# A change to a kernel

A Trainium2 kernel in raw Bass. Each change is traced through the code before it is run; then its result is given, and at the end why.

## The inputs

From the reference program:

~~~python
kernel_name = 'mk_dlrm_tower_d1_rec_r8_7775a5'
~~~

The reference program's inputs, by name, type and shape:

~~~text
r_dense_features: float32 [512, 128]
ids: int32 [512, 26]
tbl_0: float32 [125000, 128]
tbl_1: float32 [12500, 128]
tbl_2: float32 [12500, 128]
tbl_3: float32 [12500, 128]
tbl_4: float32 [1250, 128]
tbl_5: float32 [1250, 128]
tbl_6: float32 [1250, 128]
tbl_7: float32 [1250, 128]
tbl_8: float32 [1000, 128]
tbl_9: float32 [12500, 128]
tbl_10: float32 [1000, 128]
tbl_11: float32 [1000, 128]
tbl_12: float32 [1000, 128]
tbl_13: float32 [1250, 128]
tbl_14: float32 [12500, 128]
tbl_15: float32 [1250, 128]
tbl_16: float32 [1000, 128]
tbl_17: float32 [1250, 128]
tbl_18: float32 [1250, 128]
tbl_19: float32 [12500, 128]
tbl_20: float32 [12500, 128]
tbl_21: float32 [12500, 128]
tbl_22: float32 [1000, 128]
tbl_23: float32 [1000, 128]
tbl_24: float32 [1000, 128]
tbl_25: float32 [1000, 128]
W_top1: float32 [607, 512]
b_top1: float32 [512]
W_top2: float32 [512, 256]
b_top2: float32 [256]
W_top3: float32 [256, 1]
~~~

## The kernel

This version passes the check below.

~~~python
import concourse.bass as bass
from concourse import mybir
from contextlib import ExitStack
BATCH = 512
DIM = 128
TABLES = 26
FEATS = TABLES + 1
ROWS = 128
TILES = BATCH // ROWS
HID1, HID2 = 512, 256
PAIRS = FEATS * (FEATS - 1) // 2
PICKED = [8, 10, 11, 12, 16, 22]
PICKS = len(PICKED)
PICK_VOCAB = 1000
PICK_CHUNKS = 8
PICK_PARTS = PICK_VOCAB // PICK_CHUNKS
PIECES = 2
GATHERED = [i for i in range(TABLES) if i not in PICKED]
FIXED = 1 + PICKS
SLOTS = [0] + [i + 1 for i in PICKED] + [i + 1 for i in GATHERED]
RING = 4
GROUP_SIZES = [4, 4, 3, 3, 2, 2, 1, 1]
GROUPS = [range(sum(GROUP_SIZES[:g]), sum(GROUP_SIZES[:g + 1])) for g in range(len(GROUP_SIZES))]
PAIR_ROWS = FEATS - 1
BUNCH = 16
BUNCHES = ROWS // BUNCH
USES = len(GROUPS) + BUNCHES
assert sum(GROUP_SIZES) == len(GATHERED) and USES % RING == 0 and len(GROUPS) % RING == 0
WD_AT = 2
GROUPS_AFTER_PICK = [(), (0,), (1,), (2,), (3,), (4, 5, 6, 7)]
QUADS, QUAD = 4, 32
CHUNKS = -(-PAIR_ROWS // QUADS)
FREE = QUAD - PAIR_ROWS
DENSE_CHUNKS = 6
DENSE_LINES, DENSE_REST = divmod(DIM, DENSE_CHUNKS)
DENSE_BLOCKS = [(FREE * j, QUAD * j + PAIR_ROWS, min(FREE, DENSE_LINES - FREE * j), DENSE_CHUNKS)
                for j in range(QUADS)]
DENSE_BLOCKS.append((DENSE_LINES, QUAD * (QUADS - 1) + PAIR_ROWS + DENSE_LINES % FREE, 1, DENSE_REST))
H1_TILES = HID1 // 128
H2_TILES = HID2 // 128
def dlrm_tower(nc, dense_t, ids, ids_picked, tables, w_dense, w_pairs, b1, w2, b2, w3, w_sum, out):
    fp32 = mybir.dt.float32
    fp32r = mybir.dt.float32r
    i32 = mybir.dt.int32
    ALU = mybir.AluOpType
    ACT = mybir.ActivationFunctionType
    ctx = ExitStack()
    with ctx:
        def sb(name, shape, dt=fp32):
            return ctx.enter_context(nc.sbuf_tensor(name, shape, dt))
        def bank(name):
            return ctx.enter_context(nc.psum_tensor(name, [128, 512], fp32))
        def sem(name):
            return ctx.enter_context(nc.semaphore(name))
        idx = sb("idx", [ROWS, TILES, TABLES], i32)
        emb = sb("emb", [ROWS, len(GATHERED), DIM])
        fixedT = sb("fixedT", [DIM, FIXED, BATCH])
        embT = sb("embT", [DIM, ROWS, FEATS])
        pick_ids = sb("pick_ids", [PICK_PARTS, PICKS, BATCH], i32)
        vocab = sb("vocab", [PICK_PARTS, PICK_CHUNKS])
        one_hot = [sb(f"one_hot{b}", [PICK_PARTS, PICK_CHUNKS, BATCH], fp32r) for b in range(2)]
        table = sb("table", [PICK_PARTS, PICKS, PICK_CHUNKS * DIM])
        high = [sb(f"high{b}", [PICK_PARTS, PICK_CHUNKS * DIM], fp32r) for b in range(2)]
        low = [sb(f"low{b}", [PICK_PARTS, PICK_CHUNKS * DIM], fp32r) for b in range(2)]
        z = sb("z", [128, CHUNKS, ROWS])
        h1 = sb("h1", [128, H1_TILES, ROWS])
        h2 = sb("h2", [128, H2_TILES, ROWS])
        y = sb("y", [1, BATCH])
        wd_in2 = sb("wd_in2", [DIM, 2, HID1])
        wd_sb = sb("wd_sb", [DIM, HID1])
        wp_sb = sb("wp_sb", [128, CHUNKS, HID1])
        w2_sb = sb("w2_sb", [128, H1_TILES, HID2])
        w3_sb = sb("w3_sb", [128, H2_TILES])
        b1_sb = sb("b1_sb", [128, H1_TILES])
        b2_sb = sb("b2_sb", [128, H2_TILES])
        ident = sb("ident", [128, 128])
        ring = [bank(f"ring{b}") for b in range(RING)]
        ps_h1 = [bank(f"ps_h1{b}") for b in range(2)]
        ps_h2 = [bank(f"ps_h2{m}") for m in range(H2_TILES)]
        ps_y = ps_h2[0][0:1, ROWS:2 * ROWS]
        ps_pick = ps_h2
        idx0_in = sem("idx0_in")
        idx_in = sem("idx_in")
        dense_in = sem("dense_in")
        pick_ids_in = [sem(f"pick_ids_in{i}") for i in range(PICKS)]
        table_in = [sem(f"table_in{i}") for i in range(PICKS)]
        gathered = [sem(f"gathered{g}") for g in range(len(GROUPS))]
        wd_in = sem("wd_in")
        wp_in = sem("wp_in")
        w2_in = sem("w2_in")
        b1_in = sem("b1_in")
        b2_in = sem("b2_in")
        w3_in = sem("w3_in")
        ident_clear = sem("ident_clear")
        ident_ready = sem("ident_ready")
        vocab_ready = sem("vocab_ready")
        z_clear = sem("z_clear")
        wd_ready = sem("wd_ready")
        high_ready = sem("high_ready")
        low_ready = sem("low_ready")
        one_hot_ready = sem("one_hot_ready")
        picked = sem("picked")
        dense_row_in = sem("dense_row_in")
        pick_out = sem("pick_out")
        w_sum_out = sem("w_sum_out")
        w_sum_in = sem("w_sum_in")
        fixed_placed = sem("fixed_placed")
        first_placed = sem("first_placed")
        filled = sem("filled")
        emptied = [sem(f"emptied{b}") for b in range(RING)]
        h1_sum = sem("h1_sum")
        h1_ready = [sem(f"h1_ready{b}") for b in range(2)]
        h2_sum = sem("h2_sum")
        h2_ready = [sem(f"h2_ready{k}") for k in range(H2_TILES)]
        y_sum = sem("y_sum")
        y_ready = sem("y_ready")
        out_done = sem("out_done")
        block = ctx.enter_context(nc.Block())
        def group_use(t, g):
            return t * USES + g
        def bunch_use(t, i):
            return t * USES + len(GROUPS) + i
        def copy_group(eng, copy, t, g):
            eng.wait_ge(filled, group_use(t, g) + 1)
            k = len(GROUPS[g])
            src = ring[g % RING][:, 0:k * ROWS].rearrange("p (f s) -> p s f", f=k)
            first = FIXED + GROUPS[g][0]
            copy(embT[:, :, first:first + k], src).then_inc(emptied[g % RING], 1)
        def copy_bunch(eng, copy, t, i):
            eng.wait_ge(filled, bunch_use(t, i) + 1)
            src = ring[i % RING][0:PAIR_ROWS, 0:BUNCH * PAIR_ROWS].rearrange("p (s g) -> p g s", g=PAIR_ROWS)
            for j in range(QUADS):
                cols = src[:, j::QUADS, :]
                last = copy(z[QUAD * j:QUAD * j + PAIR_ROWS, 0:cols.shape[1], i * BUNCH:(i + 1) * BUNCH], cols)
            last.then_inc(emptied[i % RING], 1)
        @block.sync
        def _(sp):
            def blocks(rows):
                for first, part, lines, chunks in DENSE_BLOCKS:
                    dims = rows[first * DENSE_CHUNKS:first * DENSE_CHUNKS + lines * chunks, :]
                    yield part, lines, chunks, dims.rearrange("(i q) n -> i q n", q=chunks)
            def dense_rows(columns):
                for part, lines, chunks, src in blocks(dense_t[:, columns]):
                    sp.dma_start(z[part:part + lines, 0:chunks, :], src).then_inc(dense_row_in, 16)
            ids_v = ids.rearrange("(t p) f -> p t f", p=ROWS)
            sp.dma_start(idx[:, 0, :], ids_v[:, 0, :]).then_inc(idx0_in, 16)
            sp.dma_start(fixedT[:, 0, :], dense_t).then_inc(dense_in, 16)
            for i in range(1, PICKS):
                if i >= 2:
                    sp.wait_ge(high_ready, i - 1)
                if i == WD_AT:
                    sp.dma_start(wd_in2[:, :, :], w_dense).then_inc(wd_in, 16)
                sp.dma_start(pick_ids[:, i, :], ids_picked[i:i + 1, :].to_broadcast([PICK_PARTS, BATCH])
                             ).then_inc(pick_ids_in[i], 16)
                sp.dma_start(table[:, i, :], tables[PICKED[i]].rearrange("(p c) d -> p (c d)", c=PICK_CHUNKS)
                             ).then_inc(table_in[i], 16)
            sp.dma_start(idx[:, 1:TILES, :], ids_v[:, 1:TILES, :]).then_inc(idx_in, 16)
            sp.wait_ge(wd_ready, 1)
            sp.dma_start(w_sum, wd_sb[:, :]).then_inc(w_sum_out, 16)
            sp.wait_ge(high_ready, PICKS - 1)
            sp.dma_start(wp_sb[:, :, :], w_pairs).then_inc(wp_in, 16)
            sp.wait_ge(z_clear, 1)
            dense_rows(slice(0, ROWS))
            sp.dma_start(b1_sb[:, :], b1).then_inc(b1_in, 16)
            sp.dma_start(b2_sb[:, :], b2).then_inc(b2_in, 16)
            sp.dma_start(w3_sb[:, :], w3).then_inc(w3_in, 16)
            sp.dma_start(w2_sb[:, :, :], w2.rearrange("(k p) n -> p k n", p=128)).then_inc(w2_in, 16)
            sp.wait_ge(wp_in, 16)
            sp.wait_ge(w_sum_out, 16)
            for part, lines, chunks, src in blocks(w_sum):
                sp.dma_start(wp_sb[part:part + lines, 0:chunks, :], src).then_inc(w_sum_in, 16)
            with sp.Fori(1, TILES) as t:
                sp.wait_ge(h1_sum, t * 2)
                dense_rows(bass.ds(t * ROWS, ROWS))
            sp.wait_ge(y_ready, TILES)
            sp.dma_start(out.rearrange("b o -> o b"), y[:, :]).then_inc(out_done, 16)
            sp.wait_ge(out_done, 16)
        @block.gpsimd
        def _(pool):
            nc.gpsimd.memset(ident[:, :], 0.0).then_inc(ident_clear, 1)
            nc.gpsimd.iota(vocab[:, :], [[1, PICK_CHUNKS]], base=0, channel_multiplier=PICK_CHUNKS,
                           allow_small_or_imprecise_dtypes=True).then_inc(vocab_ready, 1)
            pool.wait_ge(ident_clear, 1)
            nc.gpsimd.affine_select(out=ident[:, :], in_=ident[:, :], compare_op=ALU.not_equal, fill=1.0,
                                    base=0, pattern=[[-1, 128]], channel_multiplier=1).then_inc(ident_ready, 1)
            nc.gpsimd.memset(z[:, :, :], 0.0).then_inc(z_clear, 1)
            pool.wait_ge(idx0_in, 16)
            for t in range(TILES):
                if t == 1:
                    pool.wait_ge(idx_in, 16)
                for g, feats in enumerate(GROUPS):
                    if t:
                        pool.wait_ge(filled, group_use(t - 1, g) + 1)
                    for k in feats:
                        i = GATHERED[k]
                        pool.indirect_dma_start(emb[:, k, :], None, tables[i],
                                                bass.IndirectOffsetOnAxis(idx[:, t, i:i + 1], 0)
                                                ).then_inc(gathered[g], 16)
        @block.tensor
        def _(pe):
            def transpose_group(t, g):
                if not (isinstance(t, int) and t == 0):
                    pe.wait_ge(gathered[g], (t + 1) * (16 * len(GROUPS[g])))
                    pe.wait_ge(emptied[g % RING], t * (USES // RING) + g // RING)
                else:
                    pe.wait_ge(gathered[g], 16 * len(GROUPS[g]))
                    if g >= RING:
                        pe.wait_ge(emptied[g % RING], g // RING)
                for n, k in enumerate(GROUPS[g]):
                    last = nc.tensor.transpose(ring[g % RING][:, n * ROWS:(n + 1) * ROWS], emb[:, k, :], ident[:, :])
                last.then_inc(filled, 1)
            def pick_table(i):
                pe.wait_ge(high_ready, i + 1)
                if i >= 2:
                    pe.wait_ge(pick_out, i - 1)
                for n, part in enumerate((high[i % 2], low[i % 2])):
                    if n:
                        pe.wait_ge(low_ready, i + 1)
                    for c in range(PICK_CHUNKS):
                        if n == 0:
                            pe.wait_ge(one_hot_ready, i * PICK_CHUNKS + c + 1)
                        last = nc.tensor.matmul(ps_pick[i % 2][:, :], part[:, c * DIM:(c + 1) * DIM],
                                                one_hot[i % 2][:, c, :], start=(c == 0 and n == 0),
                                                stop=(c == PICK_CHUNKS - 1 and n == 1))
                last.then_inc(picked, 1)
            def pair_products(t):
                pe.wait_ge(fixed_placed, t + 1)
                pe.wait_ge(first_placed, 1)
                for b in range(RING):
                    pe.wait_ge(emptied[b], bunch_use(t, b) // RING if isinstance(t, int)
                               else t * (USES // RING) + len(GROUPS) // RING)
                for i in range(BUNCHES):
                    if i >= RING:
                        pe.wait_ge(emptied[i % RING], t * (USES // RING) + (len(GROUPS) + i) // RING)
                    for n in range(BUNCH):
                        s = i * BUNCH + n
                        last = nc.tensor.matmul(ring[i % RING][0:PAIR_ROWS, n * PAIR_ROWS:(n + 1) * PAIR_ROWS],
                                                embT[:, s, 0:PAIR_ROWS], embT[:, s, 1:FEATS], start=True, stop=True)
                    last.then_inc(filled, 1)
            def h1_out(n):
                return ps_h1[n // 2][:, (n % 2) * ROWS:(n % 2 + 1) * ROWS]
            def layer1(t):
                for b in range(RING):
                    pe.wait_ge(emptied[b], (t + 1) * (USES // RING))
                pe.wait_ge(w_sum_in, 16 * len(DENSE_BLOCKS))
                pe.wait_ge(dense_row_in, (t + 1) * (16 * len(DENSE_BLOCKS)))
                for n in range(H1_TILES):
                    for q in range(CHUNKS):
                        last = nc.tensor.matmul(h1_out(n), wp_sb[:, q, n * 128:(n + 1) * 128], z[:, q, :],
                                                start=(q == 0 and n % 2 == 0), stop=(q == CHUNKS - 1), skip_group_check=True)
                    if n % 2:
                        last.then_inc(h1_sum, 1)
            def layer2(t):
                pe.wait_ge(w2_in, 16)
                for b in range(2):
                    pe.wait_ge(h1_ready[b], t + 1)
                    for m in range(H2_TILES):
                        for k in (2 * b, 2 * b + 1):
                            last = nc.tensor.matmul(ps_h2[m][:, 0:ROWS], w2_sb[:, k, m * 128:(m + 1) * 128],
                                                    h1[:, k, :], start=(k == 0), stop=(k == H1_TILES - 1))
                        if b:
                            last.then_inc(h2_sum, 1)
            def layer3(t):
                pe.wait_ge(w3_in, 16)
                for k in range(H2_TILES):
                    pe.wait_ge(h2_ready[k], t + 1)
                    last = nc.tensor.matmul(ps_y, w3_sb[:, k:k + 1], h2[:, k, :],
                                            start=(k == 0), stop=(k == H2_TILES - 1))
                last.then_inc(y_sum, 1)
            pe.wait_ge(ident_ready, 1)
            for i in range(PICKS):
                pick_table(i)
                for g in GROUPS_AFTER_PICK[i]:
                    transpose_group(0, g)
            with pe.Fori(0, TILES - 1) as t:
                pair_products(t)
                for g in (0, 1):
                    transpose_group(t + 1, g)
                layer1(t)
                for g in (2, 3):
                    transpose_group(t + 1, g)
                layer2(t)
                for g in (4, 5, 6, 7):
                    transpose_group(t + 1, g)
                layer3(t)
            pair_products(TILES - 1)
            layer1(TILES - 1)
            layer2(TILES - 1)
            layer3(TILES - 1)
        @block.vector
        def _(dve):
            dve.wait_ge(vocab_ready, 1)
            for i in range(PICKS):
                if i == WD_AT + 1:
                    dve.wait_ge(wd_in, 16)
                    nc.vector.tensor_tensor(wd_sb[:, :], wd_in2[:, 0, :], wd_in2[:, 1, :],
                                            ALU.add).then_inc(wd_ready, 1)
                dve.wait_ge(pick_ids_in[i], 16)
                if i >= 2:
                    dve.wait_ge(picked, i - 1)
                for c in range(PICK_CHUNKS):
                    nc.vector.tensor_scalar(one_hot[i % 2][:, c, :], pick_ids[:, i, :], vocab[:, c:c + 1], None,
                                            ALU.is_equal).then_inc(one_hot_ready, 1)
                dve.wait_ge(high_ready, i + 1)
                nc.vector.tensor_tensor(low[i % 2][:, :], table[:, i, :], high[i % 2][:, :].bitcast(fp32),
                                        ALU.subtract).then_inc(low_ready, 1)
            dve.wait_ge(z_clear, 1)
            dve.wait_ge(b1_in, 16)
            dve.wait_ge(b2_in, 16)
            def activate_h1(t):
                dve.wait_ge(h1_sum, t * 2 + 1)
                for n in (0, 1):
                    last = nc.vector.tensor_scalar(h1[:, n, :], ps_h1[0][:, n * ROWS:(n + 1) * ROWS],
                                                   b1_sb[:, n:n + 1], 0.0, ALU.add, ALU.max)
                last.then_inc(h1_ready[0], 1)
            def activate_h2(t):
                dve.wait_ge(h2_sum, t * H2_TILES + 1)
                nc.vector.tensor_scalar(h2[:, 0, :], ps_h2[0][:, 0:ROWS], b2_sb[:, 0:1], 0.0,
                                        ALU.add, ALU.max).then_inc(h2_ready[0], 1)
            def keep_y(t):
                dve.wait_ge(y_sum, t + 1)
                to = y[:, bass.ds(t * ROWS, ROWS)]
                nc.vector.tensor_copy(to, ps_y).then_inc(y_ready, 1)
            with dve.Fori(0, TILES - 1) as t:
                for i in range(0, BUNCHES, 2):
                    copy_bunch(dve, nc.vector.tensor_copy, t, i)
                copy_group(dve, nc.vector.tensor_copy, t + 1, 0)
                activate_h1(t)
                copy_group(dve, nc.vector.tensor_copy, t + 1, 2)
                activate_h2(t)
                copy_group(dve, nc.vector.tensor_copy, t + 1, 4)
                copy_group(dve, nc.vector.tensor_copy, t + 1, 6)
                keep_y(t)
            for i in range(0, BUNCHES, 2):
                copy_bunch(dve, nc.vector.tensor_copy, TILES - 1, i)
            activate_h1(TILES - 1)
            activate_h2(TILES - 1)
            keep_y(TILES - 1)
        @block.scalar
        def _(act):
            act.dma_start(pick_ids[:, 0, :], ids_picked[0:1, :].to_broadcast([PICK_PARTS, BATCH])
                          ).then_inc(pick_ids_in[0], 16)
            act.dma_start(table[:, 0, :], tables[PICKED[0]].rearrange("(p c) d -> p (c d)", c=PICK_CHUNKS)
                          ).then_inc(table_in[0], 16)
            def copy_pick(i):
                act.wait_ge(picked, i + 1)
                nc.scalar.copy(fixedT[:, 1 + i, :], ps_pick[i % 2][:, :]).then_inc(pick_out, 1)
            def place_fixed(t):
                nc.scalar.copy(embT[:, :, 0:FIXED],
                               fixedT[:, :, bass.ds(t * ROWS, ROWS)].rearrange("p f s -> p s f")
                               ).then_inc(fixed_placed, 1)
            for i in range(PICKS):
                act.wait_ge(table_in[i], 16)
                if i >= 2:
                    act.wait_ge(picked, i - 1)
                nc.scalar.copy(high[i % 2][:, :], table[:, i, :]).then_inc(high_ready, 1)
                if i >= 1:
                    copy_pick(i - 1)
                    for g in GROUPS_AFTER_PICK[i - 1]:
                        copy_group(act, nc.scalar.copy, 0, g)
            act.wait_ge(pick_out, PICKS - 1)
            act.wait_ge(dense_in, 16)
            nc.scalar.copy(embT[:, :, 0:PICKS], fixedT[:, 0:PICKS, 0:ROWS].rearrange("p f s -> p s f")
                           ).then_inc(first_placed, 1)
            act.wait_ge(picked, PICKS)
            nc.scalar.copy(embT[:, :, PICKS], ps_pick[(PICKS - 1) % 2][:, 0:ROWS]).then_inc(fixed_placed, 1)
            for g in GROUPS_AFTER_PICK[PICKS - 1]:
                copy_group(act, nc.scalar.copy, 0, g)
            copy_pick(PICKS - 1)
            act.wait_ge(pick_out, PICKS)
            act.wait_ge(z_clear, 1)
            act.wait_ge(b1_in, 16)
            act.wait_ge(b2_in, 16)
            def activate_h1(t):
                act.wait_ge(h1_sum, t * 2 + 2)
                for n in (2, 3):
                    last = nc.scalar.activation(h1[:, n, :], ps_h1[1][:, (n - 2) * ROWS:(n - 1) * ROWS],
                                                ACT.Relu, bias=b1_sb[:, n:n + 1])
                last.then_inc(h1_ready[1], 1)
            def activate_h2(t):
                act.wait_ge(h2_sum, t * H2_TILES + 2)
                nc.scalar.activation(h2[:, 1, :], ps_h2[1][:, 0:ROWS], ACT.Relu,
                                     bias=b2_sb[:, 1:2]).then_inc(h2_ready[1], 1)
            with act.Fori(0, TILES - 1) as t:
                for i in range(1, BUNCHES, 2):
                    copy_bunch(act, nc.scalar.copy, t, i)
                act.wait_ge(filled, group_use(t + 1, 0) + 1)
                place_fixed(t + 1)
                copy_group(act, nc.scalar.copy, t + 1, 1)
                activate_h1(t)
                copy_group(act, nc.scalar.copy, t + 1, 3)
                activate_h2(t)
                copy_group(act, nc.scalar.copy, t + 1, 5)
                copy_group(act, nc.scalar.copy, t + 1, 7)
            for i in range(1, BUNCHES, 2):
                copy_bunch(act, nc.scalar.copy, TILES - 1, i)
            activate_h1(TILES - 1)
            activate_h2(TILES - 1)
def lay_out(inputs):
    import numpy as np
    arrays = {"dense_t": np.asarray(inputs["r_dense_features"]).T, "ids": inputs["ids"]}
    arrays["ids_picked"] = np.asarray(inputs["ids"])[:, PICKED].T
    for i in range(TABLES):
        arrays[f"tbl_{i}"] = inputs[f"tbl_{i}"]
    w1 = np.asarray(inputs["W_top1"])
    arrays["w_dense"] = np.stack([w1[:DIM], w1[DIM + PAIRS:]], axis=1)
    w_pairs = np.zeros((128, CHUNKS, HID1), w1.dtype)
    row = DIM
    for a in range(FEATS):
        for b in range(a + 1, FEATS):
            f, g = sorted((SLOTS.index(a), SLOTS.index(b)))
            q, j = divmod(g - 1, QUADS)
            w_pairs[QUAD * j + f, q] = w1[row]
            row += 1
    arrays["w_pairs"] = w_pairs
    arrays["b1"] = np.asarray(inputs["b_top1"]).reshape(H1_TILES, 128).T
    arrays["w2"] = inputs["W_top2"]
    arrays["b2"] = np.asarray(inputs["b_top2"]).reshape(H2_TILES, 128).T
    arrays["w3"] = np.asarray(inputs["W_top3"]).reshape(H2_TILES, 128).T
    return {name: np.ascontiguousarray(a) for name, a in arrays.items()}
def kernel(**inputs):
    import concourse.bacc as _bacc
    from concourse import mybir as _mybir
    from concourse.bass_utils import run_bass_kernel_spmd as _run
    nc = _bacc.Bacc("TRN2", target_bir_lowering=False, num_devices=1)
    arrays = lay_out(inputs)
    ap = {name: nc.dram_tensor(f"in_{name}", a.shape, _mybir.dt.from_np(a.dtype), kind="ExternalInput").ap()
          for name, a in arrays.items()}
    out = nc.dram_tensor("out_y", (BATCH, 1), _mybir.dt.float32, kind="ExternalOutput").ap()
    w_sum = nc.dram_tensor("w_sum", (DIM, HID1), _mybir.dt.float32, kind="Internal").ap()
    dlrm_tower(nc, ap["dense_t"], ap["ids"], ap["ids_picked"], [ap[f"tbl_{i}"] for i in range(TABLES)], ap["w_dense"], ap["w_pairs"],
               ap["b1"], ap["w2"], ap["b2"], ap["w3"], w_sum, out)
    r = _run(nc, [{f"in_{name}": a for name, a in arrays.items()}], core_ids=[0])
    return r.results[0]["out_y"]
~~~

## The check

Each version is built for the chip and then run in the instruction-level simulator with its race detector on. The run must end, and the outputs must be finite and agree with the reference within bounds. A version can fail by a data race, a semaphore race, a deadlock, NaN or inf, wrong values, a read of memory that it has not written, or a refusal by the build. The simulator fills memory that was never written with NaN and refuses most reads of bytes that still belong to an earlier tile.

## Change 1, to the kernel above

~~~diff
--- before.py
+++ after.py
@@ -9,7 +9,8 @@
 TILES = BATCH // ROWS
 HID1, HID2 = 512, 256
 PAIRS = FEATS * (FEATS - 1) // 2
-PICKED = [8, 10, 11, 12, 16, 22]
+TABLE_BUFS = 3
+PICKED = [8, 10, 11, 12, 16, 22, 23]
 PICKS = len(PICKED)
 PICK_VOCAB = 1000
 PICK_CHUNKS = 8
@@ -19,26 +20,28 @@
 FIXED = 1 + PICKS
 SLOTS = [0] + [i + 1 for i in PICKED] + [i + 1 for i in GATHERED]
 RING = 4
-GROUP_SIZES = [4, 4, 3, 3, 2, 2, 1, 1]
+GROUP_SIZES = [4, 3, 3, 3, 2, 2, 1, 1]
 GROUPS = [range(sum(GROUP_SIZES[:g]), sum(GROUP_SIZES[:g + 1])) for g in range(len(GROUP_SIZES))]
-PAIR_ROWS = FEATS - 1
 BUNCH = 16
 BUNCHES = ROWS // BUNCH
 USES = len(GROUPS) + BUNCHES
 assert sum(GROUP_SIZES) == len(GATHERED) and USES % RING == 0 and len(GROUPS) % RING == 0
 WD_AT = 2
-GROUPS_AFTER_PICK = [(), (0,), (1,), (2,), (3,), (4, 5, 6, 7)]
+EARLY, LATE = range(0, 4), range(4, 8)
+GROUPS_AFTER_PICK = [(), (0,), (1,), (2,), (3,4), (5,), (6, 7)]
+SPAN = (FEATS - 1) // 2
+ROUND_CHUNKS = 3
+ROUND_COLS = FEATS // ROUND_CHUNKS
+ROUND_ROWS = ROUND_COLS * SPAN
+PITCH = FEATS + SPAN
+assert FEATS % 2 and ROUND_CHUNKS * ROUND_COLS == FEATS
+STAGE_PARTS = [(0, SPAN + 1, 0, SPAN, 0), (SPAN + 1, FEATS, 1, FEATS - 1, SPAN + 1), (0, SPAN, SPAN + 1, FEATS, FEATS)]
 QUADS, QUAD = 4, 32
-CHUNKS = -(-PAIR_ROWS // QUADS)
-FREE = QUAD - PAIR_ROWS
-DENSE_CHUNKS = 6
-DENSE_LINES, DENSE_REST = divmod(DIM, DENSE_CHUNKS)
-DENSE_BLOCKS = [(FREE * j, QUAD * j + PAIR_ROWS, min(FREE, DENSE_LINES - FREE * j), DENSE_CHUNKS)
-                for j in range(QUADS)]
-DENSE_BLOCKS.append((DENSE_LINES, QUAD * (QUADS - 1) + PAIR_ROWS + DENSE_LINES % FREE, 1, DENSE_REST))
+PAIR_ROWS = FEATS - 1
+QUAD_CHUNKS = -(-PAIR_ROWS // QUADS)
 H1_TILES = HID1 // 128
 H2_TILES = HID2 // 128
-def dlrm_tower(nc, dense_t, ids, ids_picked, tables, w_dense, w_pairs, b1, w2, b2, w3, w_sum, out):
+def dlrm_tower(nc, dense_t, ids, ids_picked, tables, w_dense, w_round, w_quad, b1, w2, b2, w3, pairs_dram, out):
     fp32 = mybir.dt.float32
     fp32r = mybir.dt.float32r
     i32 = mybir.dt.int32
@@ -59,16 +62,19 @@
         pick_ids = sb("pick_ids", [PICK_PARTS, PICKS, BATCH], i32)
         vocab = sb("vocab", [PICK_PARTS, PICK_CHUNKS])
         one_hot = [sb(f"one_hot{b}", [PICK_PARTS, PICK_CHUNKS, BATCH], fp32r) for b in range(2)]
-        table = sb("table", [PICK_PARTS, PICKS, PICK_CHUNKS * DIM])
+        table = sb("table", [PICK_PARTS, TABLE_BUFS, PICK_CHUNKS * DIM])
         high = [sb(f"high{b}", [PICK_PARTS, PICK_CHUNKS * DIM], fp32r) for b in range(2)]
         low = [sb(f"low{b}", [PICK_PARTS, PICK_CHUNKS * DIM], fp32r) for b in range(2)]
-        z = sb("z", [128, CHUNKS, ROWS])
+        stage = sb("stage", [FEATS, FEATS, ROWS])
+        z_round = sb("z_round", [ROUND_ROWS, TILES - 1, ROUND_CHUNKS, ROWS])
+        z_quad = sb("z_quad", [128, QUAD_CHUNKS, ROWS])
         h1 = sb("h1", [128, H1_TILES, ROWS])
         h2 = sb("h2", [128, H2_TILES, ROWS])
         y = sb("y", [1, BATCH])
         wd_in2 = sb("wd_in2", [DIM, 2, HID1])
         wd_sb = sb("wd_sb", [DIM, HID1])
-        wp_sb = sb("wp_sb", [128, CHUNKS, HID1])
+        w_round_sb = sb("w_round_sb", [ROUND_ROWS, ROUND_CHUNKS, HID1])
+        w_quad_sb = sb("w_quad_sb", [128, QUAD_CHUNKS, HID1])
         w2_sb = sb("w2_sb", [128, H1_TILES, HID2])
         w3_sb = sb("w3_sb", [128, H2_TILES])
         b1_sb = sb("b1_sb", [128, H1_TILES])
@@ -86,7 +92,8 @@
         table_in = [sem(f"table_in{i}") for i in range(PICKS)]
         gathered = [sem(f"gathered{g}") for g in range(len(GROUPS))]
         wd_in = sem("wd_in")
-        wp_in = sem("wp_in")
+        w_round_in = sem("w_round_in")
+        w_quad_in = sem("w_quad_in")
         w2_in = sem("w2_in")
         b1_in = sem("b1_in")
         b2_in = sem("b2_in")
@@ -100,10 +107,9 @@
         low_ready = sem("low_ready")
         one_hot_ready = sem("one_hot_ready")
         picked = sem("picked")
-        dense_row_in = sem("dense_row_in")
         pick_out = sem("pick_out")
-        w_sum_out = sem("w_sum_out")
-        w_sum_in = sem("w_sum_in")
+        pairs_out = sem("pairs_out")
+        pairs_in = sem("pairs_in")
         fixed_placed = sem("fixed_placed")
         first_placed = sem("first_placed")
         filled = sem("filled")
@@ -126,52 +132,55 @@
             src = ring[g % RING][:, 0:k * ROWS].rearrange("p (f s) -> p s f", f=k)
             first = FIXED + GROUPS[g][0]
             copy(embT[:, :, first:first + k], src).then_inc(emptied[g % RING], 1)
-        def copy_bunch(eng, copy, t, i):
+        def stage_bunch(eng, copy, t, i):
             eng.wait_ge(filled, bunch_use(t, i) + 1)
-            src = ring[i % RING][0:PAIR_ROWS, 0:BUNCH * PAIR_ROWS].rearrange("p (s g) -> p g s", g=PAIR_ROWS)
+            src = ring[i % RING][0:FEATS, 0:BUNCH * FEATS].rearrange("p (s g) -> p g s", g=FEATS)
+            copy(stage[:, :, i * BUNCH:(i + 1) * BUNCH], src).then_inc(emptied[i % RING], 1)
+        def place_bunch(eng, copy, i):
+            eng.wait_ge(filled, bunch_use(TILES - 1, i) + 1)
+            src = ring[i % RING][0:PAIR_ROWS, 0:BUNCH * FEATS].rearrange("p (s g) -> p g s", g=FEATS)
             for j in range(QUADS):
-                cols = src[:, j::QUADS, :]
-                last = copy(z[QUAD * j:QUAD * j + PAIR_ROWS, 0:cols.shape[1], i * BUNCH:(i + 1) * BUNCH], cols)
+                cols = src[:, 1 + j::QUADS, :]
+                last = copy(z_quad[QUAD * j:QUAD * j + PAIR_ROWS, 0:cols.shape[1], i * BUNCH:(i + 1) * BUNCH], cols)
             last.then_inc(emptied[i % RING], 1)
         @block.sync
         def _(sp):
-            def blocks(rows):
-                for first, part, lines, chunks in DENSE_BLOCKS:
-                    dims = rows[first * DENSE_CHUNKS:first * DENSE_CHUNKS + lines * chunks, :]
-                    yield part, lines, chunks, dims.rearrange("(i q) n -> i q n", q=chunks)
-            def dense_rows(columns):
-                for part, lines, chunks, src in blocks(dense_t[:, columns]):
-                    sp.dma_start(z[part:part + lines, 0:chunks, :], src).then_inc(dense_row_in, 16)
             ids_v = ids.rearrange("(t p) f -> p t f", p=ROWS)
             sp.dma_start(idx[:, 0, :], ids_v[:, 0, :]).then_inc(idx0_in, 16)
             sp.dma_start(fixedT[:, 0, :], dense_t).then_inc(dense_in, 16)
             for i in range(1, PICKS):
                 if i >= 2:
                     sp.wait_ge(high_ready, i - 1)
+                if i >= TABLE_BUFS:
+                    sp.wait_ge(low_ready, i - TABLE_BUFS + 1)
                 if i == WD_AT:
                     sp.dma_start(wd_in2[:, :, :], w_dense).then_inc(wd_in, 16)
                 sp.dma_start(pick_ids[:, i, :], ids_picked[i:i + 1, :].to_broadcast([PICK_PARTS, BATCH])
                              ).then_inc(pick_ids_in[i], 16)
-                sp.dma_start(table[:, i, :], tables[PICKED[i]].rearrange("(p c) d -> p (c d)", c=PICK_CHUNKS)
+                sp.dma_start(table[:, i % TABLE_BUFS, :], tables[PICKED[i]].rearrange("(p c) d -> p (c d)", c=PICK_CHUNKS)
                              ).then_inc(table_in[i], 16)
             sp.dma_start(idx[:, 1:TILES, :], ids_v[:, 1:TILES, :]).then_inc(idx_in, 16)
-            sp.wait_ge(wd_ready, 1)
-            sp.dma_start(w_sum, wd_sb[:, :]).then_inc(w_sum_out, 16)
             sp.wait_ge(high_ready, PICKS - 1)
-            sp.dma_start(wp_sb[:, :, :], w_pairs).then_inc(wp_in, 16)
-            sp.wait_ge(z_clear, 1)
-            dense_rows(slice(0, ROWS))
             sp.dma_start(b1_sb[:, :], b1).then_inc(b1_in, 16)
             sp.dma_start(b2_sb[:, :], b2).then_inc(b2_in, 16)
             sp.dma_start(w3_sb[:, :], w3).then_inc(w3_in, 16)
+            sp.dma_start(w_round_sb[:, :, :], w_round).then_inc(w_round_in, 16)
             sp.dma_start(w2_sb[:, :, :], w2.rearrange("(k p) n -> p k n", p=128)).then_inc(w2_in, 16)
-            sp.wait_ge(wp_in, 16)
-            sp.wait_ge(w_sum_out, 16)
-            for part, lines, chunks, src in blocks(w_sum):
-                sp.dma_start(wp_sb[part:part + lines, 0:chunks, :], src).then_inc(w_sum_in, 16)
-            with sp.Fori(1, TILES) as t:
-                sp.wait_ge(h1_sum, t * 2)
-                dense_rows(bass.ds(t * ROWS, ROWS))
+            def turn_pairs(t):
+                for b in range(RING):
+                    sp.wait_ge(emptied[b], (t + 1) * (USES // RING))
+                for f, f_end, g, g_end, row in STAGE_PARTS:
+                    to = pairs_dram[t, 0:FEATS * PITCH, :].rearrange("(g f) s -> f g s", f=PITCH)
+                    sp.dma_start(to[row:row + f_end - f, g:g_end, :], stage[f:f_end, g:g_end, :]).then_inc(pairs_out, 16)
+                sp.wait_ge(pairs_out, (t + 1) * (16 * len(STAGE_PARTS)))
+                turned = pairs_dram[t, :, :].rearrange("(g r) s -> g r s", r=PITCH + 1)
+                for c in range(ROUND_CHUNKS):
+                    sp.dma_start(z_round[:, t, c, :], turned[c * ROUND_COLS:(c + 1) * ROUND_COLS, 1:SPAN + 1, :]
+                                 ).then_inc(pairs_in, 16)
+            turn_pairs(0)
+            sp.dma_start(w_quad_sb[:, :, :], w_quad).then_inc(w_quad_in, 16)
+            for t in range(1, TILES - 1):
+                turn_pairs(t)
             sp.wait_ge(y_ready, TILES)
             sp.dma_start(out.rearrange("b o -> o b"), y[:, :]).then_inc(out_done, 16)
             sp.wait_ge(out_done, 16)
@@ -183,7 +192,7 @@
             pool.wait_ge(ident_clear, 1)
             nc.gpsimd.affine_select(out=ident[:, :], in_=ident[:, :], compare_op=ALU.not_equal, fill=1.0,
                                     base=0, pattern=[[-1, 128]], channel_multiplier=1).then_inc(ident_ready, 1)
-            nc.gpsimd.memset(z[:, :, :], 0.0).then_inc(z_clear, 1)
+            nc.gpsimd.memset(z_quad[:, :, :], 0.0).then_inc(z_clear, 1)
             pool.wait_ge(idx0_in, 16)
             for t in range(TILES):
                 if t == 1:
@@ -234,20 +243,37 @@
                         pe.wait_ge(emptied[i % RING], t * (USES // RING) + (len(GROUPS) + i) // RING)
                     for n in range(BUNCH):
                         s = i * BUNCH + n
-                        last = nc.tensor.matmul(ring[i % RING][0:PAIR_ROWS, n * PAIR_ROWS:(n + 1) * PAIR_ROWS],
-                                                embT[:, s, 0:PAIR_ROWS], embT[:, s, 1:FEATS], start=True, stop=True)
+                        last = nc.tensor.matmul(ring[i % RING][0:FEATS, n * FEATS:(n + 1) * FEATS],
+                                                embT[:, s, :], embT[:, s, :], start=True, stop=True)
                     last.then_inc(filled, 1)
             def h1_out(n):
                 return ps_h1[n // 2][:, (n % 2) * ROWS:(n % 2 + 1) * ROWS]
             def layer1(t):
+                pe.wait_ge(wd_ready, 1)
+                pe.wait_ge(w_round_in, 16)
+                for n in range(H1_TILES):
+                    nc.tensor.matmul(h1_out(n), wd_sb[:, n * 128:(n + 1) * 128], fixedT[:, 0, bass.ds(t * ROWS, ROWS)],
+                                     start=(n % 2 == 0), stop=False, skip_group_check=True)
+                    if n == 0:
+                        pe.wait_ge(pairs_in, (t + 1) * (16 * ROUND_CHUNKS))
+                    for c in range(ROUND_CHUNKS):
+                        last = nc.tensor.matmul(h1_out(n), w_round_sb[:, c, n * 128:(n + 1) * 128],
+                                                z_round[:, t, c, :], start=False,
+                                                stop=(c == ROUND_CHUNKS - 1), skip_group_check=True)
+                    if n % 2:
+                        last.then_inc(h1_sum, 1)
+            def last_layer1_dense():
+                for n in range(H1_TILES):
+                    nc.tensor.matmul(h1_out(n), wd_sb[:, n * 128:(n + 1) * 128], fixedT[:, 0, (TILES - 1) * ROWS:],
+                                     start=(n % 2 == 0), stop=False, skip_group_check=True)
+            def last_layer1_pairs():
+                pe.wait_ge(w_quad_in, 16)
                 for b in range(RING):
-                    pe.wait_ge(emptied[b], (t + 1) * (USES // RING))
-                pe.wait_ge(w_sum_in, 16 * len(DENSE_BLOCKS))
-                pe.wait_ge(dense_row_in, (t + 1) * (16 * len(DENSE_BLOCKS)))
+                    pe.wait_ge(emptied[b], TILES * (USES // RING))
                 for n in range(H1_TILES):
-                    for q in range(CHUNKS):
-                        last = nc.tensor.matmul(h1_out(n), wp_sb[:, q, n * 128:(n + 1) * 128], z[:, q, :],
-                                                start=(q == 0 and n % 2 == 0), stop=(q == CHUNKS - 1), skip_group_check=True)
+                    for q in range(QUAD_CHUNKS):
+                        last = nc.tensor.matmul(h1_out(n), w_quad_sb[:, q, n * 128:(n + 1) * 128], z_quad[:, q, :],
+                                                start=False, stop=(q == QUAD_CHUNKS - 1), skip_group_check=True)
                     if n % 2:
                         last.then_inc(h1_sum, 1)
             def layer2(t):
@@ -272,21 +298,35 @@
                 pick_table(i)
                 for g in GROUPS_AFTER_PICK[i]:
                     transpose_group(0, g)
-            with pe.Fori(0, TILES - 1) as t:
+            pair_products(0)
+            for g in EARLY:
+                transpose_group(1, g)
+            with pe.Fori(1, TILES - 1) as t:
+                for g in LATE:
+                    transpose_group(t, g)
                 pair_products(t)
-                for g in (0, 1):
+                for g in EARLY[:1]:
                     transpose_group(t + 1, g)
-                layer1(t)
-                for g in (2, 3):
+                layer1(t - 1)
+                for g in EARLY[1:2]:
                     transpose_group(t + 1, g)
-                layer2(t)
-                for g in (4, 5, 6, 7):
+                layer2(t - 1)
+                for g in EARLY[2:]:
                     transpose_group(t + 1, g)
-                layer3(t)
-            pair_products(TILES - 1)
-            layer1(TILES - 1)
-            layer2(TILES - 1)
-            layer3(TILES - 1)
+                layer3(t - 1)
+            t = TILES - 1
+            layer1(t - 1)
+            transpose_group(t, LATE[0])
+            layer2(t - 1)
+            transpose_group(t, LATE[1])
+            layer3(t - 1)
+            last_layer1_dense()
+            transpose_group(t, LATE[2])
+            transpose_group(t, LATE[3])
+            pair_products(t)
+            last_layer1_pairs()
+            layer2(t)
+            layer3(t)
         @block.vector
         def _(dve):
             dve.wait_ge(vocab_ready, 1)
@@ -302,9 +342,8 @@
                     nc.vector.tensor_scalar(one_hot[i % 2][:, c, :], pick_ids[:, i, :], vocab[:, c:c + 1], None,
                                             ALU.is_equal).then_inc(one_hot_ready, 1)
                 dve.wait_ge(high_ready, i + 1)
-                nc.vector.tensor_tensor(low[i % 2][:, :], table[:, i, :], high[i % 2][:, :].bitcast(fp32),
+                nc.vector.tensor_tensor(low[i % 2][:, :], table[:, i % TABLE_BUFS, :], high[i % 2][:, :].bitcast(fp32),
                                         ALU.subtract).then_inc(low_ready, 1)
-            dve.wait_ge(z_clear, 1)
             dve.wait_ge(b1_in, 16)
             dve.wait_ge(b2_in, 16)
             def activate_h1(t):
@@ -321,21 +360,36 @@
                 dve.wait_ge(y_sum, t + 1)
                 to = y[:, bass.ds(t * ROWS, ROWS)]
                 nc.vector.tensor_copy(to, ps_y).then_inc(y_ready, 1)
-            with dve.Fori(0, TILES - 1) as t:
+            def stage_bunches(t):
                 for i in range(0, BUNCHES, 2):
-                    copy_bunch(dve, nc.vector.tensor_copy, t, i)
-                copy_group(dve, nc.vector.tensor_copy, t + 1, 0)
-                activate_h1(t)
-                copy_group(dve, nc.vector.tensor_copy, t + 1, 2)
-                activate_h2(t)
-                copy_group(dve, nc.vector.tensor_copy, t + 1, 4)
-                copy_group(dve, nc.vector.tensor_copy, t + 1, 6)
-                keep_y(t)
+                    stage_bunch(dve, nc.vector.tensor_copy, t, i)
+            def group(t, g):
+                copy_group(dve, nc.vector.tensor_copy, t, g)
+            stage_bunches(0)
+            for g in EARLY[0::2]:
+                group(1, g)
+            with dve.Fori(1, TILES - 1) as t:
+                for g in LATE[0::2]:
+                    group(t, g)
+                dve.wait_ge(pairs_out, t * (16 * len(STAGE_PARTS)))
+                stage_bunches(t)
+                group(t + 1, EARLY[0])
+                activate_h1(t - 1)
+                activate_h2(t - 1)
+                group(t + 1, EARLY[2])
+                keep_y(t - 1)
+            t = TILES - 1
+            activate_h1(t - 1)
+            group(t, LATE[0])
+            activate_h2(t - 1)
+            keep_y(t - 1)
+            group(t, LATE[2])
+            dve.wait_ge(z_clear, 1)
             for i in range(0, BUNCHES, 2):
-                copy_bunch(dve, nc.vector.tensor_copy, TILES - 1, i)
-            activate_h1(TILES - 1)
-            activate_h2(TILES - 1)
-            keep_y(TILES - 1)
+                place_bunch(dve, nc.vector.tensor_copy, i)
+            activate_h1(t)
+            activate_h2(t)
+            keep_y(t)
         @block.scalar
         def _(act):
             act.dma_start(pick_ids[:, 0, :], ids_picked[0:1, :].to_broadcast([PICK_PARTS, BATCH])
@@ -345,15 +399,11 @@
             def copy_pick(i):
                 act.wait_ge(picked, i + 1)
                 nc.scalar.copy(fixedT[:, 1 + i, :], ps_pick[i % 2][:, :]).then_inc(pick_out, 1)
-            def place_fixed(t):
-                nc.scalar.copy(embT[:, :, 0:FIXED],
-                               fixedT[:, :, bass.ds(t * ROWS, ROWS)].rearrange("p f s -> p s f")
-                               ).then_inc(fixed_placed, 1)
             for i in range(PICKS):
                 act.wait_ge(table_in[i], 16)
                 if i >= 2:
                     act.wait_ge(picked, i - 1)
-                nc.scalar.copy(high[i % 2][:, :], table[:, i, :]).then_inc(high_ready, 1)
+                nc.scalar.copy(high[i % 2][:, :], table[:, i % TABLE_BUFS, :]).then_inc(high_ready, 1)
                 if i >= 1:
                     copy_pick(i - 1)
                     for g in GROUPS_AFTER_PICK[i - 1]:
@@ -368,7 +418,6 @@
                 copy_group(act, nc.scalar.copy, 0, g)
             copy_pick(PICKS - 1)
             act.wait_ge(pick_out, PICKS)
-            act.wait_ge(z_clear, 1)
             act.wait_ge(b1_in, 16)
             act.wait_ge(b2_in, 16)
             def activate_h1(t):
@@ -381,21 +430,40 @@
                 act.wait_ge(h2_sum, t * H2_TILES + 2)
                 nc.scalar.activation(h2[:, 1, :], ps_h2[1][:, 0:ROWS], ACT.Relu,
                                      bias=b2_sb[:, 1:2]).then_inc(h2_ready[1], 1)
-            with act.Fori(0, TILES - 1) as t:
+            def stage_bunches(t):
                 for i in range(1, BUNCHES, 2):
-                    copy_bunch(act, nc.scalar.copy, t, i)
-                act.wait_ge(filled, group_use(t + 1, 0) + 1)
+                    stage_bunch(act, nc.scalar.copy, t, i)
+            def group(t, g):
+                copy_group(act, nc.scalar.copy, t, g)
+            def place_fixed(t):
+                act.wait_ge(filled, group_use(t, 0) + 1)
+                nc.scalar.copy(embT[:, :, 0:FIXED],
+                               fixedT[:, :, bass.ds(t * ROWS, ROWS)].rearrange("p f s -> p s f")
+                               ).then_inc(fixed_placed, 1)
+            stage_bunches(0)
+            place_fixed(1)
+            for g in EARLY[1::2]:
+                group(1, g)
+            with act.Fori(1, TILES - 1) as t:
+                for g in LATE[1::2]:
+                    group(t, g)
+                act.wait_ge(pairs_out, t * (16 * len(STAGE_PARTS)))
+                stage_bunches(t)
                 place_fixed(t + 1)
-                copy_group(act, nc.scalar.copy, t + 1, 1)
-                activate_h1(t)
-                copy_group(act, nc.scalar.copy, t + 1, 3)
-                activate_h2(t)
-                copy_group(act, nc.scalar.copy, t + 1, 5)
-                copy_group(act, nc.scalar.copy, t + 1, 7)
+                activate_h1(t - 1)
+                group(t + 1, EARLY[1])
+                activate_h2(t - 1)
+                group(t + 1, EARLY[3])
+            t = TILES - 1
+            activate_h1(t - 1)
+            group(t, LATE[1])
+            activate_h2(t - 1)
+            group(t, LATE[3])
+            act.wait_ge(z_clear, 1)
             for i in range(1, BUNCHES, 2):
-                copy_bunch(act, nc.scalar.copy, TILES - 1, i)
-            activate_h1(TILES - 1)
-            activate_h2(TILES - 1)
+                place_bunch(act, nc.scalar.copy, i)
+            activate_h1(t)
+            activate_h2(t)
 def lay_out(inputs):
     import numpy as np
     arrays = {"dense_t": np.asarray(inputs["r_dense_features"]).T, "ids": inputs["ids"]}
@@ -404,15 +472,21 @@
         arrays[f"tbl_{i}"] = inputs[f"tbl_{i}"]
     w1 = np.asarray(inputs["W_top1"])
     arrays["w_dense"] = np.stack([w1[:DIM], w1[DIM + PAIRS:]], axis=1)
-    w_pairs = np.zeros((128, CHUNKS, HID1), w1.dtype)
+    w_round = np.zeros((ROUND_ROWS, ROUND_CHUNKS, HID1), w1.dtype)
+    w_quad = np.zeros((128, QUAD_CHUNKS, HID1), w1.dtype)
     row = DIM
     for a in range(FEATS):
         for b in range(a + 1, FEATS):
             f, g = sorted((SLOTS.index(a), SLOTS.index(b)))
             q, j = divmod(g - 1, QUADS)
-            w_pairs[QUAD * j + f, q] = w1[row]
+            w_quad[QUAD * j + f, q] = w1[row]
+            d = g - f
+            if d > SPAN:
+                f, d = g, FEATS - d
+            w_round[f % ROUND_COLS * SPAN + d - 1, f // ROUND_COLS] = w1[row]
             row += 1
-    arrays["w_pairs"] = w_pairs
+    arrays["w_round"] = w_round
+    arrays["w_quad"] = w_quad
     arrays["b1"] = np.asarray(inputs["b_top1"]).reshape(H1_TILES, 128).T
     arrays["w2"] = inputs["W_top2"]
     arrays["b2"] = np.asarray(inputs["b_top2"]).reshape(H2_TILES, 128).T
@@ -427,8 +501,9 @@
     ap = {name: nc.dram_tensor(f"in_{name}", a.shape, _mybir.dt.from_np(a.dtype), kind="ExternalInput").ap()
           for name, a in arrays.items()}
     out = nc.dram_tensor("out_y", (BATCH, 1), _mybir.dt.float32, kind="ExternalOutput").ap()
-    w_sum = nc.dram_tensor("w_sum", (DIM, HID1), _mybir.dt.float32, kind="Internal").ap()
-    dlrm_tower(nc, ap["dense_t"], ap["ids"], ap["ids_picked"], [ap[f"tbl_{i}"] for i in range(TABLES)], ap["w_dense"], ap["w_pairs"],
-               ap["b1"], ap["w2"], ap["b2"], ap["w3"], w_sum, out)
+    pairs_dram = nc.dram_tensor("pairs_dram", (TILES - 1, FEATS * (PITCH + 1), ROWS), _mybir.dt.float32,
+                                kind="Internal").ap()
+    dlrm_tower(nc, ap["dense_t"], ap["ids"], ap["ids_picked"], [ap[f"tbl_{i}"] for i in range(TABLES)],
+               ap["w_dense"], ap["w_round"], ap["w_quad"], ap["b1"], ap["w2"], ap["b2"], ap["w3"], pairs_dram, out)
     r = _run(nc, [{f"in_{name}": a for name, a in arrays.items()}], core_ids=[0])
     return r.results[0]["out_y"]
~~~

### Trace

1. The diff in order.
- Constants: PICKED grows to 7, GROUP_SIZES becomes [4,3,3,3,2,2,1,1], and SPAN=13, PITCH=40, ROUND_ROWS=117 and STAGE_PARTS are new.
- Buffers: `table` has 3 slots; `stage`, `z_round`, `z_quad`, `w_round_sb`, `w_quad_sb` replace `z` and `wp_sb`.
- Semaphores: `pairs_out`, `pairs_in`, `w_round_in`, `w_quad_in` are new.
- sync: table slots are reused; `turn_pairs` goes through `pairs_dram`.
- tensor: products are 27x27, `layer1` is split, and the schedule is pipelined by one tile.
- vector and scalar: `stage_bunches`, `place_bunch`, new group order.
- Host: `w_round`, `w_quad`, `pairs_dram`.

2. Counts. GATHERED = 26-7 = 19, and 4+3+3+3+2+2+1+1 = 19. USES = 16 and RING = 4. GROUPS_AFTER_PICK has 7 entries. FIXED = 8, and the last group ends at column 27 of `embT`.

3. SBUF bytes per partition.
- idx 416, emb 19·512 = 9728, fixedT 8·2048 = 16384, embT 128·27·4 = 13824, pick_ids 7·2048 = 14336, vocab 32.
- one_hot 2·16384 = 32768, table 12288, high and low 16384.
- stage 13824, z_round 3·3·512 = 4608, z_quad 7·512 = 3584, h1 2048, h2 1024, y 2048.
- wd_in2 4096, wd_sb 2048, w_round_sb 6144, w_quad_sb 14336, w2_sb 4096, small weights about 32, ident 512.
- The sum is about 174.6 KB, below the 208 KiB of the Trainium skill's SBUF page. PSUM is 4+2+2 = 8 banks.

4. Table slot reuse. Load i=3 writes slot 0, read by the scalar copy of pick 0 and the subtraction of pick 0. The waits are `high_ready >= 2` and `low_ready >= 1`. For i=6: `high_ready >= 5`, `low_ready >= 4`, covering pick 3. The scalar read of `table[3]` is high 4. Both readers are closed. Does a cycle arise? low 4 needs picked 2 and high 4, none of which needs table 6.

5. Pick tail with PICKS = 7. The last pick uses bank 0, `ps_pick[(PICKS - 1) % 2]` = 6 % 2 = 0. Before it, `pick_out >= 5` protects bank 0 from pick 4. `layer2` writes `ps_h2[0]` later; `copy_pick(6)` must have read it. layer2(0) waits for `h1_ready[1]`, which scalar increments after that copy. `first_placed` copies columns 0..6 and column 7 comes from the last pick, rows 0:128. Correct.

6. Pick-phase ring uses. Groups 3 and 4 follow pick 4: group 4 waits `emptied[0] >= 1`, whose copy of group 0 follows `copy_pick(1)`. Group 5 needs group 1, copied after pick 2; 6 and 7 need groups 2 and 3. Scalar copies group 3 after `copy_pick(4)`, reached once high 5 is made, which needs picked 4. PE at pick 6 needs high 7, which needs picked 5, and scalar then copies pick 5 and group 5. No cycle.

7. Products. A bunch writes 16·27 = 432 columns in one bank, within 512. Bank reuse: pair_products(0) waits `emptied[b] >= 2`, and i>=4 waits 3. In the Fori, t·4+2. For t=3, bunch_use(3,b)//4 is 14 for b 0..3: (48+8+b)//4 = 14. Good. transpose_group(1,g), g 0..3: `emptied >= 4`. `filled` order: products(0) 9..16, EARLY of 1 17..20, LATE of 1 21..24, products(1) 25..32. group_use(1,4)+1 = 21. Use order remains monotone across tiles.

8. Who empties which bank, and can two increments race? `emptied[0]` is incremented by vector for groups 0, 4 and bunches 0, 4; bank 1 by scalar, 2 by vector, 3 by scalar. Tile 0 groups all come from scalar, though: bank 0 value 2 is reached by scalar, and PE waits for 2 before issuing bunch 0, so vector's increment 3 comes later. Closed.

9. embT reuse. `copy_group(1, g)` overwrites columns products(0) read. Its wait is `filled >= 17+g`, after all products(0). `place_fixed(1)` waits 17 too. Products(1) wait `fixed_placed >= 2` and each `emptied[b] >= 6`, covering all groups. In the last tile products(3) wait `fixed_placed >= 4`: place_fixed(1), 2, 3 plus the first gives 4.

10. emb reuse. Pool waits `filled >= group_use(t-1,g)+1` before gathering tile t; the transpose that reads is counted. Each group gives `16 * len` per tile. Does vector or scalar reading change? No.

11. Stage reuse. stage_bunches(t) waits `pairs_out >= 48t` on both engines, the total of all DMAs issued so far; the next tile's stores cannot be issued until `emptied` reaches the new count. Could the sp store at t read unfinished stage? It waits all four `emptied[b] >= 4(t+1)`, which is after bunches 4..7. For t=0 no prior stores exist. Closed. Could PE advance to let `emptied` pass 4(t+1) and matter? sp waits are ge, harmless; but stage is then not overwritten without `pairs_out`.

12. The DRAM layout. Row g, offset f in pitch 40 gives line 40g+f. STAGE_PARTS: f 0..13 with g 0..12 to row 0..13; f 14..26 with g 1..25 to row 14..26; f 0..12 with g 14..26 to row 27..39. The turned view has pitch 41: element (g, r) is line 41g+r = 40g + (g+r), r in 1..13, so offset f' = g+r. Pair (g, (g+r) mod 27). For g=0, f' 1..13: part 1 covers g 0, f up to 13. For g=12, f' 13..25: 13 is part 1 (g end exclusive 13, f end 14), 14..25 part 2. For g=13, f' 14..26: part 2. g=14: 15..27, 27 is part 3 f=0. g=25: 26..38, 26 is part 2, g end 26 exclusive so 25 included; 27..38 part 3. g=26: 27..39, part 3. All read lines are written. The size 27·41 = 1107 lines holds `[0:1080]` and the reshape.

13. STAGE_PARTS itself must be rechecked for its tuple: `(0, SPAN + 1, 0, SPAN, 0)` is f 0..13, g 0..12; `(SPAN + 1, FEATS, 1, FEATS - 1, ...)` is f 14..26, g 1..25; third `(0, SPAN, SPAN + 1, FEATS, FEATS)` is f 0..12, g 14..26. As used in step 12. Do the three stores overlap? Offsets 0..13, 14..26 and 27..39 are disjoint.

14. z_round shape. `turned[c*9:(c+1)*9, 1:14, :]` is [9,13,128] in DRAM, and the destination `z_round[:, t, c, :]` is [117,128]. The element counts agree (117·128 = 14976), but the shapes differ in rank. Is a DMA between unequal shapes accepted? The passing code had equal shapes: `z[part:part + lines, 0:chunks, :]` is [lines, chunks, 128] against [i,q,n]. Other DMAs also match. The row order g-major, r-minor matches partitions 13g+(r-1). Whether the builder balances such a pair is not printed, and the Trainium skill does not say; a deliberate use suggests element counts suffice.

15. Weights. For pair f<g, d=g-f≤13: pair (f, f+d) at row f%9·13+d-1, chunk f//9. For d>13, it starts at g with 27-d. This matches step 12, and the product is symmetric. Quad: column `1 + j::4` is g = 1+j+4q, so q,j = divmod(g-1,4). Columns j=0: 1,5..25 gives 7; j=1: 2..26 gives 7; j=2: 3..23 gives 6. Unwritten z_quad is zeroed by Pool, guarded by `z_clear` on both engines. The f range is 0..25. Duplicates and diagonals have zero weight.

16. layer1 banks. n=0 starts ps_h1[0]; n=1 shares its bank with start False, and its columns have cleared bits, so they overwrite. For the last tile `last_layer1_dense` starts n=0, then n=1 dense, and n=2, 3 likewise; all accumulate afterwards. Before rewriting ps_h1, are tile 2's readers done? layer2(2) waited both `h1_ready` at 3. In the loop, layer1(t-1) follows layer3(t-2), equally guarded. Reading fixedT row 0 needs `dense_in`, which scalar waited before `first_placed`, awaited by PE.

17. h1 reuse: vector activate_h1(t) waits h1_sum 2t+1, after PE's layer2(t-1), in order. ps_y shares bank with ps_h2[0]: layer2 of the next tile starts after? keep_y(t-1) on vector precedes activate_h1(t), and `h1_ready[0]` gates layer2. In the tail, `activate_h2; keep_y; group; ...; activate_h1(3)` holds. layer3 into bank 0 waits `h2_ready[0]`; layer3's `start` clears bits only after layer2 finished.

18. Deadlock run, loop t=1. PE: LATE of 1 (needs `emptied >= 5`, from EARLY copies), products(1), transpose(2,0) needs `emptied[0] >= 8`, then layer1(0) needs `pairs_in >= 48`. Vector stages 1 after `pairs_out >= 48`, copies group(2,0), then activate_h1(0). Scalar: place_fixed(2) waits filled 33, given by transpose(2,0), issued before layer1. EARLY[1] copied after activate_h1; PE transposes it between. Vector group(2,2) follows activate_h2(0), then keep_y. PE layer3 is after EARLY[2:]. Those need emptied at 8, besides their gathers. Tail: activate_h1(2), group(3,4), where PE does layer1, LATE[0], layer2, LATE[1], layer3. Scalar matches: LATE[1] before activate_h2(2); PE issues layer2 then LATE[1]. No cycle. sp turn_pairs(2) needs `emptied >= 12` from stage of tile 2 only.

19. Forecast weighing. Weights `w_quad_in`, `w_round_in`, `wd_ready` are waited. `turned` reads after `pairs_out` totals 48(t+1). DRAM tiles are separate by t. The riskiest new access is the sheared read of `pairs_dram`, closed by `sp.wait_ge(pairs_out, (t + 1) * (16 * len(STAGE_PARTS)))` and the coverage in step 12. The rank mismatch of step 14 remains a small doubt. A pass is expected.

Verdict before the run: it passes the check (chance of passing: 82 in 100).

### Result

The version failed with a semaphore race.

~~~text
SemaphoreRace: SP (I-103) increments semaphore 143:pairs_in from 48 to 64 and is not ordered after PE (I-1674)'s wait for it >= 48, which can be met by SP (I-91) (incremented it to 16), SP (I-92) (incremented it to 32), SP (I-93) (incremented it to 48) and also by SP (I-92) (incremented it to 32), SP (I-93) (incremented it to 48) and this update: on hardware the wait may pass after either.
~~~

## Trying a fix

The new `turn_pairs(0)` issues three loads that raise `pairs_in` to 16, 32 and 48 (I-91, I-92, I-93). PE's wait for 48 is the one in `layer1(0)`. I-103, from 48 to 64, is the first load of `turn_pairs(1)`. SP reaches it after `emptied[b] >= 8` and `pairs_out >= 96`, neither of which, to the detector, orders it after PE's wait or after the counted increments: products(1) and LATE of tile 1 precede `layer1(0)` on PE. To the detector, the added `.then_inc(pairs_in, 16)` thus lets I-92, I-93 and I-103 make 48 with I-91 unfinished. A repair can order each tile's loads after PE's wait or after the counted increments. SP waiting for its own earlier loads supplies the latter, with one line for both later tiles, without holding SP on PE. `pairs_out` already has such a wait.

~~~diff
--- before.py
+++ after.py
@@ -174,4 +174,6 @@
                     sp.dma_start(to[row:row + f_end - f, g:g_end, :], stage[f:f_end, g:g_end, :]).then_inc(pairs_out, 16)
                 sp.wait_ge(pairs_out, (t + 1) * (16 * len(STAGE_PARTS)))
+                if t:
+                    sp.wait_ge(pairs_in, t * (16 * ROUND_CHUNKS))
                 turned = pairs_dram[t, :, :].rearrange("(g r) s -> g r s", r=PITCH + 1)
                 for c in range(ROUND_CHUNKS):
~~~

SP now waits for 48 before tile 1's loads and 96 before tile 2's, so every increment beyond a PE wait follows all increments which that wait counts. The awaited loads are already issued and need nothing further from PE, so no cycle arises, and no buffer or semaphore is added. The remaining risk is a second fault behind the race, in the sheared DRAM read or the last tile's bank order; both recount cleanly, so a pass is likely. Chance of passing: 88 in 100.

The patched version passed the check.

The run confirms that one wait orders `pairs_in` for both later tiles, and that no second fault stops the check; the patched version was not run on a chip. The patch cures the fault. It gives up at most the overlap of one tile's loads with unfinished loads of the tile before: the stores still go first, and the added wait does not hold SP for PE's `layer1`. No other printed place needs the same mending.

## Why change 1 failed

The deciding rule: an increment that a wait does not count must be ordered after that wait, or after the increments that the wait counts. The Trainium skill's DMA page gives the ground for it: DMAs in flight on one semaphore can fill each other's count, and issue order is not completion order. That page reports stale data observed from this on trn2.

Before the change, `sp.wait_ge(h1_sum, t * 2)` kept the next tile's row loads behind the previous `layer1`, and so behind its wait.

The trace in hindsight. Step 18 quoted "`pairs_in >= 48`" only to look for a cycle. Step 19 then closed the path with `pairs_out` and never asked which increments can make 48. The printed order showed it: `turn_pairs` waits for its stores but ends with three loads that SP never awaits, and PE runs `pair_products(t)` before `layer1(t - 1)`.

Step 5 named the wrong guard. `layer2` first writes `ps_h2[0]` after `h1_ready[0]`, before it waits for `h1_ready[1]`. The bank is safe because `pair_products(1)` waits for `fixed_placed >= 2`, and scalar's `place_fixed(1)` comes after `act.wait_ge(pick_out, PICKS)`.

Step 6 numbers the highs in two ways. Its "high 5" holds only as the index `i`; counted as in that step's "high 7" it is the sixth `high_ready` increment. That one waits for `picked >= 4`, so the finding of no cycle stands.

Step 14's rank mismatch was no fault: the patched version keeps that DMA and passes.

To carry over. When DMAs of several tiles share one counting semaphore, check for each wait value that every increment beyond it is ordered after the wait itself, or after all the increments that the wait counts. A wait on a different semaphore shows this where what it waits for is itself ordered after that wait, as `h1_sum` was before the change; the detector did not accept the one for the stores here.
